# A change to a kernel

A Trainium2 kernel in raw Bass. Each change is traced through the code before it is run; then its result is given, and at the end why.

## The inputs

From the reference program:

~~~python
kernel_name = 'mk_decoder_postln_d1_seqx_r4_99ec3c'
~~~

The reference program's inputs, by name, type and shape:

~~~text
x: float32 [4, 1024, 256]
ctx_768: float32 [4, 64, 192]
mask_BxS2_bf1: bool [4, 64]
L0_attn_norm1_w: float32 [256]
L0_attn_norm2_w: float32 [256]
L0_attn_in_proj_w: float32 [1024, 256]
L0_attn_in_proj_b: float32 [1024]
L0_attn_conv_w: float32 [512, 1, 4]
L0_attn_conv_b: float32 [512]
L0_attn_x_proj_w: float32 [96, 512]
L0_attn_dt_proj_w: float32 [512, 64]
L0_attn_dt_proj_b: float32 [512]
L0_attn_A_log: float32 [512, 16]
L0_attn_D_ssm: float32 [512]
L0_attn_out_proj_w: float32 [256, 512]
L0_attn_out_proj_b: float32 [256]
L0_attn_proj_write_w: float32 [256, 256]
L0_attn_proj_read_w: float32 [256, 256]
L0_attn_decay: float32 []
L0_xattn_Wq: float32 [256, 256]
L0_xattn_Wk: float32 [192, 256]
L0_xattn_Wv: float32 [192, 256]
L0_xattn_Wo: float32 [256, 256]
L0_ffn_Wg: float32 [256, 8]
L0_ffn_bg: float32 [8]
L0_ffn_W1: float32 [8, 256, 1024]
L0_ffn_b1: float32 [8, 1024]
L0_ffn_W2: float32 [8, 1024, 256]
L0_ffn_b2: float32 [8, 256]
L0_ffn_gamma: float32 [256]
L0_ffn_beta: float32 [256]
~~~

## The kernel

This version passes the check below. Parts that the changes do not touch are left out, as marked.

~~~python
from contextlib import ExitStack
import numpy as np
import concourse.bass as bass
from concourse import mybir
ALU = mybir.AluOpType
ACT = mybir.ActivationFunctionType
AX = mybir.AxisListType
F32 = mybir.dt.float32
BF16 = mybir.dt.bfloat16
I32 = mybir.dt.int32
U32 = mybir.dt.uint32
U8 = mybir.dt.uint8
P = 128
# ... lines 14 to 20 left out
RING = 4
BANK = 512
def offsets(stages):
    at, first = 0, {}
    for name, count in stages:
        first[name] = at
        at += count
    return first, at
def decoder_layer(nc, x, ctxT, ctx_mask, norm1_w, norm2_w, in_wT, in_b, conv_w, conv_b, xp_wT, dt_wT, dt_b,
                  A_log, D_ssm, out_wT, out_b, write_wT, read_wT, decay, Wq, Wk, Wv, Wo,
                  Wg, bg, W1, b1, W2, b2, gamma, beta, out):
    B, T, D = x.shape
    DI = out_wT.shape[0]
    NS = A_log.shape[2]
    R = dt_wT.shape[0]
    TAPS = conv_w.shape[2]
    CD, M = ctxT.shape[1], ctxT.shape[2]
    HEADS = 16
    HD = D // HEADS
    E = Wg.shape[1]
    HID = W1.shape[2]
    TT = T // P
    KD = D // P
    KI = DI // P
    HALF = T // 2
    JT = HALF // P
# ... lines 47 to 49 left out
    NT = B * T // P
    CP = CD // 2
    VW = HD + 1
# ... lines 53 to 57 left out
    OFF_A, PER_A = offsets(SEQ_A)
    OFF_D, PER_D = offsets(SEQ_D)
    SETUP_D = 8
# ... lines 61 to 68 left out
    def bank_d(stage, j):
        return (OFF_D[stage] + j) % RING
    END_A, END_D = B * PER_A, SETUP_D + B * PER_D
# ... lines 72 to 77 stand in the diff
        def sb(name, shape, dt=F32):
            return ctx.enter_context(nc.sbuf_tensor(name, shape, dt))
        def sem(name):
            return ctx.enter_context(nc.semaphore(name))
        psA = ctx.enter_context(nc.psum_tensor("psA", [P, RING, BANK], F32))
        psD = ctx.enter_context(nc.psum_tensor("psD", [P, RING, BANK], F32))
        c_dram = nc.dram_tensor("c_dram", (2 * B * 2 * NS, T // 2), F32, kind="Internal").ap()
# ... lines 85 to 91 stand in the diff
        out_w_sb = sb("out_w_sb", [P, KI, D])
# ... lines 93 to 95 left out
        read_w_sb = sb("read_w_sb", [P, KD, D])
        wq_sb = sb("wq_sb", [P, KD, D])
        wo_sb = sb("wo_sb", [P, KD, D])
# ... lines 99 to 108 left out
        strip = sb("strip", [P, T])
        kT = sb("kT", [P, KD, B, M])
        vdup = sb("vdup", [P, B, D])
        eps_sb = sb("eps_sb", [P, 3])
# ... lines 113 to 129 left out
        tap_sum = sb("tap_sum", [P, 2, KI])
# ... lines 131 to 137 stand in the diff
            at[0] += n
            assert at[0] <= WORDS, at
            return arena[:, at[0] - n:at[0]]
        def by_token(words):
            return words.rearrange("p (t d) -> p t d", d=D)
        def by_ring(words):
            return words.rearrange("p (r t) -> p r t", t=HALF)
        def by_half(words):
            return words.rearrange("p (u r t) -> p u r t", u=2, t=HALF)
        xin = carve(2 * TT * D).rearrange("p (u t d) -> p u t d", u=2, d=D)
# ... lines 148 to 154 stand in the diff
        dt = by_half(carve(2 * KI * HALF))
        soft_e = by_ring(carve(KI * HALF))
        dtu = soft_e
        soft_ln_flat = carve(KI * HALF)
        soft_ln = by_ring(soft_ln_flat)
        unused = by_token(soft_ln_flat)
        series = by_ring(carve(2 * HALF))
# ... lines 162 to 171 stand in the diff
        y = y_flat.rearrange("p (u k t) -> p u k t", u=2, k=KI)
# ... lines 173 to 175 left out
        base = by_token(carve(TT * D))
# ... lines 177 to 187 left out
        vblk = carve(HEADS * VW).rearrange("p (q r d) -> p q r d", r=2, d=VW)
# ... lines 189 to 198 stand in the diff
        b2_sb = carve(2 * D).rearrange("p (u f) -> p u f", u=2)
# ... lines 200 to 211 stand in the diff
        logit, top, topf, sel1, sel2, sel, cum = (by_expert(small, n) for n in range(7))
        topi = by_expert(small, 7).bitcast(U32)
        place, total, weighed = (by_expert(small2, n) for n in range(3))
        rest = small2[:, 3 * NT * E:4 * NT * E].rearrange("p (k t) -> p k t", k=8)
        over = write_w_sb[:, 0, :].rearrange("p (e j) -> p e j", e=E)
        steps = write_w_sb[:, 1, :].rearrange("p (e j) -> p e j", e=E)
# ... lines 218 to 239 stand in the diff
        write_T = h_ring[:, 0, :].rearrange("p (k f) -> p k f", k=KD)
# ... lines 241 to 255 left out
        dve_full, dve_drained = sem("dve_full"), sem("dve_drained")
        consts_step = sem("consts_step")
        consts_ready = sem("consts_ready")
# ... lines 259 to 280 left out
        da_ready = sem("da_ready")
# ... lines 282 to 288 stand in the diff
        y_kept = sem("y_kept")
# ... lines 290 to 299 left out
        route_step = sem("route_step")
# ... lines 301 to 307 stand in the diff
        xs_loaded = sem("xs_loaded")
        w_ready = [sem("w_ready0"), sem("w_ready1")]
        tileT_full = sem("tileT_full")
        tileT_ready = sem("tileT_ready")
# ... lines 312 to 315 left out
        hidT_ready = sem("hidT_ready")
# ... lines 317 to 339 stand in the diff
        IN = [(-58, -58), (-55, -55), (-52, -52), (-49, -49)]
        TAP = [-57, -54, -51, -48]
# ... lines 342 to 348 stand in the diff
        SERIES = [-27, -26, -19, -18]
# ... lines 350 to 362 stand in the diff
                  ("xd", [XD], [XD_OUT], "act"), ("bcT", [(BCT, BCT)], [BCT_OUT], "act"),
                  ("z", [(t, t) for t in Z], Z_OUT, "act"), ("uT", [(t, t) for t in UT], UT_OUT, "act"),
# ... lines 365 to 371 stand in the diff
            bg_claim[name, i, j] = (bank, free_at[bank])
            assert free_at[bank] is None or free_at[bank][0] <= first + 1
# ... lines 374 to 384 left out
        def turns_of(c, table):
            found = [(item_for(c, t), j) for j, t in enumerate(table)]
            return [(i, j) for i, j in found if i is not None]
        def pieces_of(c, table):
            found = [(item_for(c, t), j, piece) for j, pair in enumerate(table) for piece, t in enumerate(pair)]
# ... lines 390 to 396 left out
        def alone(engine):
            engine.sem_inc(waits_passed, 1)
# ... lines 399 to 424 left out
        def heads_job(t):
# ... lines 426 to 433 stand in the diff
        block = ctx.enter_context(nc.Block())
        loads = [
# ... lines 436 to 455 left out
# ... lines 456 to 465 stand in the diff
            engine.dma_start(w2_sb[:, r, :, :], W2[one].rearrange("a (k p) f -> p (a k) f", p=P)).then_inc(w_ready[r], 16)
            engine.dma_start(b1_sb[:, r, :], b1[one, :].broadcast_to([P, HID])).then_inc(w_ready[r], 16)
            engine.dma_start(b2_sb[:, r, :], b2[one, :].broadcast_to([P, D])).then_inc(w_ready[r], 16)
# ... lines 469 to 472 left out
        def _(sp):
            sp.sem_inc(x2_stored, 16)
            for u in range(2):
                sp.dma_start(xin[:, u, :, :], x[u].rearrange("(t p) d -> p t d", p=P)).then_inc(x_loaded[u], 16)
            for dst, src in loads[0::2]:
                sp.dma_start(dst, src).then_inc(w_loaded, 16)
# ... lines 479 to 488 stand in the diff
# ... lines 489 to 548 left out
# ... lines 549 to 556 stand in the diff
            tiles = sp.value_load(bound[0:1, E:E + 1], min_val=FEWEST, max_val=TILES)
            with sp.Fori(0, tiles + 1) as i:
                sp.wait_ge(tileT_full, i + 2)
                sp.wait_ge(xs_loaded, i * 16 + 16)
                alone(sp)
# ... lines 562 to 574 stand in the diff
            pool.memset(pairmask[:, :], 1.0).then_inc(consts_step, 1)
            pool.memset(below[:, :], 1.0).then_inc(consts_step, 1)
            pool.iota(iota_i, pattern=[[1, T]], base=-1, channel_multiplier=-1).then_inc(consts_ready, 1)
            pool.iota(expert_i[:, :], pattern=[[1, E]], base=0, channel_multiplier=0).then_inc(consts_ready, 1)
            pool.wait_ge(consts_step, 4)
            pool.affine_select(out=below[:, :], in_=below[:, :], compare_op=ALU.is_ge, fill=0.0, base=-1,
                               pattern=[[1, P]], channel_multiplier=-1).then_inc(consts_ready, 1)
            pool.affine_select(out=ident[:, :], in_=ident[:, :], compare_op=ALU.not_equal, fill=1.0, base=0,
                               pattern=[[-1, P]], channel_multiplier=1).then_inc(consts_ready, 1)
            pool.affine_select(out=headmask[:, :], in_=headmask[:, :], compare_op=ALU.is_ge, fill=0.0, base=0,
                               pattern=[[-HD, 8]], channel_multiplier=1).then_inc(consts_step, 1)
            pool.wait_ge(consts_step, 5)
            pool.affine_select(out=headmask[:, :], in_=headmask[:, :], compare_op=ALU.is_ge, fill=0.0, base=HD - 1,
                               pattern=[[HD, 8]], channel_multiplier=-1).then_inc(consts_ready, 1)
            pool.affine_select(out=pairmask[:, 0:1], in_=pairmask[:, 0:1], compare_op=ALU.is_ge, fill=0.0,
                               base=M - 1, pattern=[[0, 1]], channel_multiplier=-1).then_inc(consts_ready, 1)
# ... lines 591 to 657 left out
            for b in range(B):
# ... lines 659 to 661 left out
                if b == 0:
                    pool.wait_ge(bg_by_dve, taken("mo", ITEMS - 1, JT - 1))
                pool.tensor_tensor(base[:, :, :], base[:, :, :], xin[:, u, :, :], ALU.add).then_inc(sum01, 1)
                pool.wait_ge(sum01, b + 1)
                pool.wait_ge(o2_again, b * 16 + 16)
# ... lines 667 to 677 stand in the diff
            pool.wait_ge(dve_drained, END_D + 7 + RING)
# ... lines 679 to 684 left out
            def keep_results(e):
                first, end = expert_tiles(pool, e)
                with pool.Fori(first, end) as i:
                    pool.wait_ge(xs_loaded, i * 16 + 16 * LEAD)
                    alone(pool)
                    pool.dma_start(token_now, token_of[:, bass.ds(i + LEAD, 1)]).then_inc(token_moved, 16)
# ... lines 691 to 700 stand in the diff
                    end = keep_results(pair * 2 + r)
                    pool.wait_ge(y_ready, end + 1)
# ... lines 703 to 715 stand in the diff
                act.dma_start(dst, src).then_inc(w_loaded, 16)
            act.sem_inc(act_drained, RING)
# ... lines 718 to 722 left out
            act.activation(lng[:, 2:3], lng[:, 1:2], ACT.Exp, scale=-1.0).then_inc(act_setup, 1)
# ... lines 724 to 751 left out
            def log_rms(i):
                act.wait_ge(squares, JT * (i + 1))
                act.activation(inv_rms[:, 0, :], mean_sq[:, :], ACT.Ln, scale=1.0 / D, bias=eps_sb[:, 0:1]).then_inc(inverse, 1)
            def find_rms(i):
# ... lines 756 to 758 left out
# ... lines 759 to 766 stand in the diff
# ... lines 767 to 771 left out
                act.activation(xm[:, f, :], psD[:, bg_bank("in", i, f), :], ACT.Identity,
                               scale=conv_w_sb[:, f, TAPS - 1:TAPS], bias=tap_bias[:, f:f + 1]).then_inc(tap0_ready, 1)
# ... lines 774 to 909 left out
            act.sem_inc(gelu_ready, 2)
            tile_turned(0)
            act.wait_ge(routed, 1)
            with act.Fori(0, E // 2) as pair:
                for r in range(2):
                    first, end = expert_tiles(act, pair * 2 + r)
                    gelu(first)
                    tile_turned(first + 1)
# ... lines 918 to 928 stand in the diff
                pe.wait_ge(act_drained, job + 1)
            def claim_d(job):
                pe.wait_ge(dve_drained, job + 1)
            def turn(b, stage, src, ready=None, first=0):
                for j in range(2 * KD):
                    k, half = j % KD, j // KD
                    if ready is not None and k == 0:
                        pe.wait_ge(ready, first + (half + 1) * JT)
# ... lines 937 to 941 left out
            def product(out_ap, pairs):
                for i, (lhs, rhs) in enumerate(pairs):
                    mm = pe.matmul(out_ap, lhs, rhs, start=i == 0, stop=i == len(pairs) - 1)
                return mm
# ... lines 946 to 977 left out
            def turn_y(i, j):
                pe.wait_ge(y_kept, (i + 1) * KI)
                claim_bg("turn", i, j)
# ... lines 981 to 995 stand in the diff
                        mm.then_inc(bg_full, 1)
            def turn_xn(i, k):
                pe.wait_ge(normed, (i + 1) * JT)
                claim_bg("xnT", i, k)
# ... lines 1000 to 1010 stand in the diff
                        mm.then_inc(bg_full, 1)
# ... lines 1012 to 1018 stand in the diff
# ... lines 1019 to 1048 left out
            def open_y(i, f):
                if i > 0:
                    pe.wait_ge(y_kept, (i - 1) * KI + f + 1)
                for j in range(JT):
                    mm = pe.matmul(psA[:, f, j * P:(j + 1) * P], xm[:, f, j * P:(j + 1) * P], diag_d[:, f, :],
                                   start=j == 0, stop=False, skip_group_check=True)
# ... lines 1055 to 1062 stand in the diff
                                   is_transpose=True, start=False, stop=n == NS - 1, skip_group_check=True)
                mm.then_inc(summed, 1)
            claim_a(job_a(0, "oT", 0) + RING - 1)
            claim_d(job_d(0, "mem", 0) + RING - 1)
            pe.wait_ge(diag_ready, KI)
# ... lines 1068 to 1073 stand in the diff
                    turn_y(i, j)
                for i, j, piece in pieces_of(c, MO):
# ... lines 1076 to 1247 left out
            with pe.Fori(0, E // 2) as pair:
                for r in range(2):
                    first, end = expert_tiles(pe, pair * 2 + r)
# ... lines 1251 to 1255 left out
                    with pe.Fori(first, end - 1) as i:
# ... lines 1257 to 1259 left out
                        turn_tile(i + 2)
# ... lines 1261 to 1266 stand in the diff
            def sum_halo(src, dst, ready):
# ... lines 1268 to 1270 left out
                for tap in range(1, TAPS - 1):
                    cols = TAPS - 1 - tap
                    dve.tensor_tensor(halo_tmp[:, tap - 1, :, 0:cols], src[:, :, tap:],
                                      conv_w_sb[:, :, tap:tap + 1].broadcast_to([P, KI, cols]), ALU.mult).then_inc(halo_ready, 1)
                for tap in range(1, TAPS - 1):
                    cols = TAPS - 1 - tap
                    dve.wait_ge(halo_ready, step + 2 + tap)
                    dve.tensor_tensor(dst[:, :, 0:cols], dst[:, :, 0:cols], halo_tmp[:, tap - 1, :, 0:cols], ALU.add)\
                       .then_inc(halo_ready, 1)
# ... lines 1280 to 1286 stand in the diff
            dve.tensor_scalar(lng[:, 4:5], lng[:, 0:1], -1.0, 0.0, ALU.mult, ALU.max).then_inc(dve_setup, 1)
            dve.wait_ge(act_setup, 4)
            dve.tensor_scalar(negA[:, :, :], alog_sb[:, :, :], -1.0, None, ALU.mult).then_inc(dve_setup, 1)
            dve.wait_ge(dve_setup, 3)
            dve.tensor_scalar(lng[:, 5:6], lng[:, 4:5], lng[:, 3:4], -1.0, ALU.add, ALU.mult).then_inc(dve_setup, 1)
            dve.tensor_scalar(mask_row[:, :, :], mask_u8[:, :, :], -1.0, -MASKED, ALU.add, ALU.mult).then_inc(dve_setup, 1)
# ... lines 1293 to 1514 left out
            def link(ins, wait=True):
                nonlocal route
                route += 1
                ins.then_inc(route_step, 1)
                if wait:
                    dve.wait_ge(route_step, route)
# ... lines 1521 to 1534 left out
            link(dve.reciprocal(rest[:, 3, :], rest[:, 2, :]))
            link(dve.tensor_tensor(rest[:, 4, :], rest[:, 1, :], rest[:, 3, :], ALU.mult))
# ... lines 1537 to 1543 stand in the diff
                   .then_inc(dve_drained, 1)
            dve.wait_ge(dve_drained, END_D + 6 + RING)
            for e in range(E):
                link(dve.tensor_tensor_scan(cum[:, :, e], ones[:, 0:NT], total[:, :, e], 0.0, ALU.mult, ALU.add),
                     wait=e == E - 1)
# ... lines 1549 to 1555 left out
            link(dve.tensor_copy(bound[:, 0:E], firsts), wait=False)
            link(dve.tensor_copy(bound[:, E:E + 1], ends[:, E - 1:E]), wait=False)
            link(dve.tensor_scalar(firsts, firsts, float(P), None, ALU.mult))
            link(dve.tensor_tensor(place, place, firsts.unsqueeze(1).broadcast_to([P, NT, E]), ALU.add))
# ... lines 1560 to 1566 stand in the diff
            link(dve.tensor_scalar(slot_hi, scaled, ROUNDER, None, ALU.subtract))
            link(dve.tensor_scalar(slot_lo, slot_hi, float(P), None, ALU.mult))
            link(dve.tensor_tensor(slot_lo, place_of, slot_lo, ALU.subtract))
            for c in range(2 * NT // 16):
                dve.tensor_tensor(one_lo[:, 16 * c:16 * c + 16, :], column.unsqueeze(1).broadcast_to([P, 16, P]),
# ... lines 1572 to 1581 stand in the diff
                dve.tensor_tensor(hid[:, n * BANK:(n + 1) * BANK], psD[:, n, :],
                                  b1_sb[:, r, n * BANK:(n + 1) * BANK], ALU.add).then_inc(hid_ready, 1)
            def copy_turned(i, d=0):
                for n in range(2):
                    dve.wait_ge(turn_full, i * 2 + (2 * d + n + 3))
# ... lines 1587 to 1595 stand in the diff
            dve.wait_ge(routed, 1)
            with dve.Fori(0, E // 2) as pair:
                for r in range(2):
                    first, end = expert_tiles(dve, pair * 2 + r)
                    dve.wait_ge(w_ready[r], pair * 64 + 64)
# ... lines 1601 to 1603 left out
                    with dve.Fori(first, end - 1) as i:
# ... lines 1605 to 1607 left out
# ... lines 1608 to 1650 stand in the diff
    def rows(v):
# ... lines 1652 to 1683 left out
~~~

## The check

Each version is built for the chip and then run in the instruction-level simulator with its race detector on. The run must end, and the outputs must be finite and agree with the reference within bounds. A version can fail by a data race, a semaphore race, a deadlock, NaN or inf, wrong values, a read of memory that it has not written, or a refusal by the build. The simulator fills memory that was never written with NaN and refuses most reads of bytes that still belong to an earlier tile. The race detector takes semaphore waits and drains, with what follows from them, as order. Queue order serves between TensorE's matmuls and transposes, except in the row-tile case below; on another engine it does not order a compute instruction's write after an earlier compute instruction's read, whatever the distance. It also counts as data races, when nothing orders them, two engines on one PSUM bank and 32-partition quadrant, reads included; two matmuls from different row tiles of one tiling mode into one bank and quadrant; and two Pool instructions in which different Q7 cores both read or both write the same 16 partitions, the cores being counted from each operand's start partition. A wait on an engine's compute instruction covers its earlier compute instructions. Most reads of SBUF or PSUM bytes last written under another tensor's name are refused, padding included.

## Change 1, to the kernel above

~~~diff
--- before.py
+++ after.py
@@ -72,6 +72,8 @@
     FEWEST = 2 * B * T // P
     TILES = FEWEST + 2 * E
     STEPS = B * T // P
+    FT = 4
+    FG = B * T // P // FT
     ROUNDER = 1.5 * 2.0 ** 23
     LEAD = 3
     with ExitStack() as ctx:
@@ -85,7 +87,7 @@
         o2_dram = nc.dram_tensor("o2_dram", (B, TT, P, D), F32, kind="Internal").ap()
         x1_dram = nc.dram_tensor("x1_dram", (B, TT, P, D), F32, kind="Internal").ap()
         x2_dram = nc.dram_tensor("x2_dram", (NT, P, D), F32, kind="Internal").ap()
-        ys_dram = nc.dram_tensor("ys_dram", (TILES * P, D), F32, kind="Internal").ap()
+        ys_dram = nc.dram_tensor("ys_dram", (1 + 2 * NT * P, D), F32, kind="Internal").ap()
         ident = sb("ident", [P, P])
         ones = sb("ones", [P, P])
         in_w_sb = sb("in_w_sb", [P, KD, 2 * DI])
@@ -131,7 +133,7 @@
         diag_d = sb("diag_d", [P, KI, P])
         mx = sb("mx", [P, 2, 8])
         rsum = sb("rsum", [P, 2, HEADS])
-        WORDS = 42008
+        WORDS = 41560
         arena = sb("arena", [P, WORDS])
         at = [0]
         def carve(n):
@@ -148,7 +150,6 @@
         gate = by_ring(carve(KI * HALF))
         yT_flat = carve(JT * DI)
         yT = yT_flat.rearrange("p (t d) -> p t d", d=DI)
-        zeros = yT_flat[:, 0:4 * D]
         xnT = by_half(carve(2 * KD * HALF))
         xm = by_ring(carve(KI * HALF))
         xd = carve(HALF)
@@ -162,10 +163,10 @@
         is_small = carve(KI * HALF // 4).bitcast(U8).rearrange("p (r t) -> p r t", r=KI)
         uT = carve(2 * JT * DI).rearrange("p (u j d) -> p u j d", u=2, j=JT)
         carve(14)
-        c_rows = by_ring(carve(2 * HALF))
+        c_rows = by_ring(carve(4 * HALF))
         carve(2)
-        da_ring = by_ring(carve(5 * HALF))
-        h_ring = by_ring(carve(12 * HALF))
+        da_ring = by_ring(carve(6 * HALF))
+        h_ring = by_ring(carve(8 * HALF))
         g_flat = carve(2 * JT * DI)
         g = g_flat.rearrange("p (u j d) -> p u j d", u=2, j=JT)
         y_flat = carve(2 * KI * P)
@@ -189,10 +190,12 @@
         o2 = by_token(carve(TT * D))
         at[0] = 0
         x2 = carve(NT * D).rearrange("p (t d) -> p t d", d=D)
-        ys = carve(TILES * D).rearrange("p (t d) -> p t d", d=D)
-        ys_flat = ys.rearrange("p t d -> p (t d)")
-        x2T = ys_flat[:, 0:NT * D].rearrange("p (k t) -> p k t", k=KD)
-        picked = ys_flat[:, 0:2 * NT * D].rearrange("p (r t d) -> p r t d", r=2, d=D)
+        work = carve(2 * NT * (P + TILES + LEAD))
+        x2T = work[:, 0:NT * D].rearrange("p (k t) -> p k t", k=KD)
+        pick = work[:, 0:4 * 2 * FT * D].rearrange("p (u r t d) -> p u r t d", u=4, r=2, d=D)
+        z = work[:, 8 * FT * D:12 * FT * D].rearrange("p (u t d) -> p u t d", u=4, d=D)
+        y_out = carve(D)
+        dg = carve(2 * 2 * FT * P).rearrange("p (u n c) -> p u n c", u=2, c=P)
         w1_sb = carve(2 * KD * HID).rearrange("p (u k f) -> p u k f", u=2, k=KD)
         w2_sb = carve(2 * KH * D).rearrange("p (u k f) -> p u k f", u=2, k=KH)
         b1_sb = carve(2 * HID).rearrange("p (u f) -> p u f", u=2)
@@ -200,12 +203,14 @@
         hidT = carve(HID).rearrange("p (k t) -> p k t", k=KH)
         tileT = carve(KD * P).rearrange("p (k t) -> p k t", k=KD)
         token_of = carve(TILES + LEAD).bitcast(U32)
-        one_lo = ys_flat[:, 0:2 * NT * P].rearrange("p (n c) -> p n c", c=P)
-        one_hi = ys_flat[:, 2 * NT * P:2 * NT * (P + TILES + LEAD)].rearrange("p (n c) -> p n c", c=TILES + LEAD)
+        pair_of = carve(TILES + LEAD).bitcast(U32)
+        pair_f, wrap = (carve(TILES + LEAD) for _ in range(2))
+        one_lo = work[:, 0:2 * NT * P].rearrange("p (n c) -> p n c", c=P)
+        one_hi = work[:, 2 * NT * P:2 * NT * (P + TILES + LEAD)].rearrange("p (n c) -> p n c", c=TILES + LEAD)
         small = in_w_sb[:, :, :].rearrange("p k f -> p (k f)")
         small2 = out_w_sb[:, :, :].rearrange("p k f -> p (k f)")
         tile_in, stage = write_w_sb[:, 0, :], write_w_sb[:, 1, :]
-        token_now = read_w_sb[:, 1, 0:1].bitcast(U32)
+        token_now, pair_now = (read_w_sb[:, 1, n:n + 1].bitcast(U32) for n in (0, 1))
         hid, act_hid = small[:, 0:HID], small[:, HID:2 * HID]
         def by_expert(words, n):
             return words[:, n * NT * E:(n + 1) * NT * E].rearrange("p (t e) -> p t e", e=E)
@@ -218,22 +223,21 @@
         steps_i = read_w_sb[:, 1, :].bitcast(I32).rearrange("p (e j) -> p e j", e=E)
         slot_hi, slot_lo, scaled = (top_words.rearrange("p t e -> p (t e)")[:, 0:2 * NT] for top_words in (top, topf, sel1))
         column_i, column = wq_sb[:, 0, 0:P].bitcast(I32), wq_sb[:, 1, 0:P]
-        token_i, token = wo_sb[:, 0, 0:NT].bitcast(I32), wo_sb[:, 1, 0:NT]
+        pair_i, pair_id = wo_sb[:, 0, 0:2 * NT].bitcast(I32), wo_sb[:, 1, 0:2 * NT]
         count = read_w_sb[:, 0, 0:E]
         ends = read_w_sb[:, 0, E:2 * E]
         firsts = read_w_sb[:, 0, 2 * E:3 * E]
         bound = sb("bound", [P, E + 1], I32)
-        slot = sb("slot", [P, 2, NT], U32)
         below = sb("below", [P, P])
         wg_sb = sb("wg_sb", [P, KD, E])
         bg_sb = sb("bg_sb", [P, E])
         expert_id = sb("expert_id", [P, E])
         expert_i = sb("expert_i", [P, E], I32)
-        gamma_sb, beta_sb = (strip[:, n * D:(n + 1) * D] for n in (1, 2))
-        fstats = strip[:, 0:12 * TT].rearrange("p (u t c) -> p u t c", u=2, c=6)
-        faggr = strip[:, 12 * TT:16 * TT].rearrange("p (u t c) -> p u t c", u=2, c=2)
-        frt = strip[:, 16 * TT:20 * TT].rearrange("p (u r t) -> p u r t", u=2, r=2)
-        acc = picked[:, 0]
+        gamma_sb = sb("gamma_sb", [P, D])
+        beta_sb = sb("beta_sb", [P, D])
+        fstats = strip[:, 0:24 * FT].rearrange("p (u t c) -> p u t c", u=4, c=6)
+        faggr = strip[:, 24 * FT:32 * FT].rearrange("p (u t c) -> p u t c", u=4, c=2)
+        frt, fnb = (strip[:, n * 4 * FT:(n + 1) * 4 * FT].rearrange("p (u t) -> p u t", u=4) for n in (8, 9))
         iota_i = base[:, 0:T // D, :].rearrange("p t d -> p (t d)").bitcast(I32)
         ctx_sb = g_flat[0:CP, 0:2 * B * 2 * M].rearrange("p (c b m) -> p c b m", c=2, b=B)
         wk_sb = g_flat[0:CP, 1024:1024 + 2 * D].rearrange("p (c d) -> p c d", c=2)
@@ -282,7 +286,7 @@
         dbu_full = sem("dbu_full")
         scanned = sem("scanned")
         c_stored = sem("c_stored")
-        c_loaded = [sem(f"c_loaded{q}") for q in range(2)]
+        c_loaded = [sem(f"c_loaded{q}") for q in range(4)]
         carried = sem("carried")
         c_weighed = sem("c_weighed")
         summed = sem("summed")
@@ -301,7 +305,6 @@
         gap_exp = sem("gap_exp")
         routed = sem("routed")
         steps_ready = sem("steps_ready")
-        xs_zeroed = sem("xs_zeroed")
         gathered = sem("gathered")
         token_moved = sem("token_moved")
         one_hot = sem("one_hot")
@@ -317,23 +320,28 @@
         y_full = sem("y_full")
         y_ready = sem("y_ready")
         y_stored = sem("y_stored")
-        picked_in = [sem(f"picked_in{q}") for q in range(B)]
+        pair_ready = sem("pair_ready")
+        y_free = sem("y_free")
+        pick_in = [sem(f"pick_in{q}") for q in range(4)]
+        dg_ready = sem("dg_ready")
+        combined = sem("combined")
+        beta_added = sem("beta_added")
+        fin_stats, inverted, fin_normed = ([sem(f"{name}{n}") for n in range(2)] for name in ("fin_stats", "inverted", "fin_normed"))
         x2_stored = sem("x2_stored")
         x2_first = sem("x2_first")
         x2_middle = sem("x2_middle")
         eps_ready = sem("eps_ready")
         expert_ready = sem("expert_ready")
-        fin_step = sem("fin_step")
-        norm_loaded = sem("norm_loaded")
-        fin_root = sem("fin_root")
-        stored = sem("stored")
+        fin_root = [sem("fin_root0"), sem("fin_root1")]
+        fin_sum = sem("fin_sum")
+        stored = [sem(f"stored{q}") for q in range(4)]
         waits_passed = sem("waits_passed")
-        CONSTS = 10
+        CONSTS = 9
         CHUNKS = NS * KI
         ITEMS = 16
         RUN = ITEMS * CHUNKS
         TAIL = 96
-        DA_SLOTS, H_SLOTS, C_SLOTS = 5, 12, 2
+        DA_SLOTS, H_SLOTS, C_SLOTS = 6, 8, 4
         FILL_BANKS = 2
         FILL_AHEAD, SUM_AFTER, DECAY_AHEAD, WEIGH_AFTER = 2, 6, 4, 4
         NORM, XNT, XNT_OUT = -63, [-61, -60], [-60, -59]
@@ -342,7 +350,7 @@
         CONV = [(-56, -55, -54), (-53, -52, -51), (-50, -49, -48), (-47, -46, -45)]
         HALO = -64
         SILU_CONV, SILU_GATE = -43, 85
-        XD, XD_OUT, BCT, BCT_OUT = (-41, -40), -39, -38, -37
+        XD, XD_OUT, BCT, BCT_OUT = (-41, -41, -40, -40), -39, -38, -37
         Z, Z_OUT = [-37, -35, -33, -31], [-36, -34, -32, -30]
         SMALL = [-34, -32, -30, -28]
         SLOPE, LOGS = [-33, -31, -23, -22], -28
@@ -350,13 +358,13 @@
         REPLACE, FINISH, TIMES = [-25, -24, -16, -15], [-23, -22, -13, -12], [-21, -20, -10, -9]
         UT, UT_OUT = [-19, -18, -9, -8], [-18, -17, -8, -7]
         SQUARE, RMS_LOG, RMS = [-120, -117, -114, -111], -92, -90
-        XB = 1
+        XB, OPEN = 1, [6, 7, 8, 9]
         GATE, GATE_OUT = [(58, 58), (60, 60), (61, 61), (62, 62)], [59, 61, 62, 63]
         KEEP_Y = [67, 68, 69, 70]
         TURN, TURN_OUT = [110, 113, 116, 119], [111, 114, 117, 120]
         MO, MO_OUT = [(114, 114), (117, 117), (120, 120), (123, 123)], [116, 119, 122, 125]
-        KEEP_O2 = [127, 131, 135, 139]
-        KEEP_X1, NEXT_X = 140, -43
+        KEEP_O2 = [t + 1 for t in MO_OUT]
+        KEEP_X1, NEXT_X = MO_OUT[-1] + 4, -43
         CONV_OUT = [taps[-1] for taps in CONV]
         STAGES = (("turn", [(t, t) for t in TURN], TURN_OUT, "dve"), ("mo", MO, MO_OUT, "dve"),
                   ("xnT", [(t, t) for t in XNT], XNT_OUT, "act"), ("in", IN, CONV_OUT, "dve"),
@@ -365,7 +373,7 @@
                   ("gate", GATE, GATE_OUT, "act"))
         bg_jobs = sorted((i * CHUNKS + first, i * CHUNKS + last, i * CHUNKS + outs[j], order, by, name, i, j)
                          for order, (name, turns, outs, by) in enumerate(STAGES)
-                         for j, (first, last) in enumerate(turns) for i in range(ITEMS))
+                         for j, (first, *_, last) in enumerate(turns) for i in range(ITEMS))
         bg_claim, free_at = {}, [None, None]
         for first, last, out_at, order, by, name, i, j in bg_jobs:
             bank = min((0, 1), key=lambda b: -1000 if free_at[b] is None else free_at[b][0])
@@ -426,8 +434,8 @@
             return order_a.index(("heads", t, 0))
         GAP_STEP = NT + 1
         SEL_STEP = GAP_STEP + NT + 4
-        FIN_NORM = 3 * TT + 1
-        FIN_PER = TT + TT + 2 * FIN_NORM + 3
+        def sums_of(grp, t):
+            return (psA if grp % 4 < 2 else psD)[:, grp % 2 * 2 + t // 2, t % 2 * D:(t % 2 + 1) * D]
         batch_order = [0, 1, 3, 2]
         turn_order = [(k, 2 * q + half) for q in batch_order for half in range(2) for k in range(KD)]
         assert CH == 2 * B and x2_out.offset == x2[:, NT - TT:NT, :].offset
@@ -456,10 +464,11 @@
             (wv_sb[:, :, :], Wv.rearrange("(c p) f -> p c f", p=CP)),
             (wg_sb[:, :, :], Wg.rearrange("(k p) f -> p k f", p=P)),
             (bg_sb[:, :], bg.rearrange("(a n) -> a n", a=1).broadcast_to([P, E])),
+            (gamma_sb[:, :], gamma.rearrange("(a n) -> a n", a=1).broadcast_to([P, D])),
+            (beta_sb[:, :], beta.rearrange("(a n) -> a n", a=1).broadcast_to([P, D])),
         ] + [(ctx_sb[:, :, b, r * M:(r + 1) * M], ctxT[b].rearrange("(c p) m -> p c m", p=CP))
              for b in range(B) for r in range(2)]
         LOADED = 16 * len(loads)
-        ZEROED = 16 * ((TILES - FEWEST) // 4)
         def load_expert(engine, e, r):
             one = bass.ds(e, 1)
             engine.dma_start(w1_sb[:, r, :, :], W1[one].rearrange("a (k p) f -> p (a k) f", p=P)).then_inc(w_ready[r], 16)
@@ -479,10 +488,6 @@
             def keep_x2(b):
                 sp.wait_ge(ln_done, b * (2 * TT) + 2 * TT)
                 sp.dma_start(x2_dram[bass.ds(b * TT, TT)].rearrange("t p d -> p t d"), x2_out).then_inc(x2_stored, 16)
-            sp.wait_ge(consts_ready, 1)
-            rows = ys_dram[FEWEST * P:TILES * P, :].rearrange("(p r) d -> p (r d)", p=P)
-            for c in range((TILES - FEWEST) // 4):
-                sp.dma_start(rows[:, c * 4 * D:(c + 1) * 4 * D], zeros[:, :]).then_inc(xs_zeroed, 16)
             def store_c(i):
                 sp.wait_ge(bg_by_act, taken("xd", i, 0))
                 sp.dma_start(c_dram[i * NS:(i + 1) * NS, :], xd[R + NS:R + 2 * NS, :]).then_inc(c_stored, 16)
@@ -549,8 +554,6 @@
             sp.wait_ge(ln_done, B * 2 * TT)
             sp.dma_start(x2[:, 2 * TT:3 * TT, :], x2_dram[2 * TT:3 * TT].rearrange("t p d -> p t d")).then_inc(x2_middle, 16)
             keep_x2(B - 1)
-            for dst, src in ((gamma_sb, gamma), (beta_sb, beta)):
-                sp.dma_start(dst, src.rearrange("(a n) -> a n", a=1).broadcast_to([P, D])).then_inc(norm_loaded, 16)
             sp.wait_ge(routed, 1)
             sp.wait_ge(gathered, 16)
             sp.dma_start(tile_in, stage).then_inc(xs_loaded, 16)
@@ -562,13 +565,26 @@
                 sp.wait_ge(gathered, i * 16 + 32)
                 sp.dma_start(tile_in, stage).then_inc(xs_loaded, 16)
             out_v = out.rearrange("b (t p) d -> p (b t) d", p=P)
-            for q in range(B):
-                sp.wait_ge(fin_step, FIN_PER * (q + 1))
-                sp.dma_start(out_v[:, q * TT:(q + 1) * TT, :], acc[:, q * TT:(q + 1) * TT, :]).then_inc(stored, 16)
-            sp.wait_ge(stored, 16 * B)
+            pairs = ys_dram[1:1 + 2 * NT * P, :].rearrange("(r grp t p) d -> grp r p t d", r=2, t=FT, p=P)
+            def load_pairs(grp):
+                if grp >= 4:
+                    sp.wait_ge(combined, grp - 3)
+                for r in range(2):
+                    sp.dma_start(pick[:, grp % 4, r, :, :], pairs[grp, r]).then_inc(pick_in[grp % 4], 16)
+            def store_out(grp):
+                sp.wait_ge(fin_normed[1], FT * (grp + 1))
+                sp.dma_start(out_v[:, grp * FT:(grp + 1) * FT, :], z[:, grp % 4, :, :]).then_inc(stored[grp % 4], 16)
+            sp.wait_ge(y_free, tiles + 1)
+            alone(sp)
+            for grp in range(FG + 6):
+                if grp < FG:
+                    load_pairs(grp)
+                if 0 <= grp - 6:
+                    store_out(grp - 6)
+            for q in range(4):
+                sp.wait_ge(stored[q], 16 * (FG // 4))
         @block.gpsimd
         def _(pool):
-            pool.memset(zeros[:, :], 0.0).then_inc(consts_ready, 1)
             pool.memset(ident[:, :], 0.0).then_inc(consts_step, 1)
             pool.memset(ones[:, :], 1.0).then_inc(consts_ready, 1)
             pool.memset(headmask[:, :], 1.0 / float(HD) ** 0.5).then_inc(consts_step, 1)
@@ -667,11 +683,11 @@
                 pool.tensor_tensor(base[:, :, :], base[:, :, :], o2[:, :, :], ALU.add).then_inc(base_ready, 1)
                 pool.wait_ge(base_ready, b * 2 + 1)
                 pool.tensor_scalar(base[:, :, :], base[:, :, :], SHRINK, 1.0, ALU.mult, ALU.mult).then_inc(base_ready, 1)
-            pool.wait_ge(xs_zeroed, ZEROED)
             pool.wait_ge(ln_done, B * 2 * TT)
             pool.iota(steps_i, pattern=[[0, E], [P, STEPS]], base=0, channel_multiplier=0).then_inc(steps_ready, 1)
             pool.iota(column_i, pattern=[[1, P]], base=0, channel_multiplier=0).then_inc(steps_ready, 1)
-            pool.iota(token_i, pattern=[[P, NT]], base=0, channel_multiplier=1).then_inc(steps_ready, 1)
+            pool.iota(pair_i, pattern=[[P, 2 * NT]], base=1, channel_multiplier=1).then_inc(steps_ready, 1)
+            pool.sem_inc(y_free, 1)
             for e in range(2):
                 load_expert(pool, e, e)
             pool.wait_ge(x2_stored, 16 * (B + 1))
@@ -691,10 +707,14 @@
                     pool.wait_ge(token_moved, i * 16 + 16)
                     alone(pool)
                     pool.indirect_dma_start(stage, None, x2_rows, bass.IndirectOffsetOnAxis(token_now, 0)).then_inc(gathered, 16)
+                    pool.wait_ge(pair_ready, i + 1)
+                    alone(pool)
                     pool.wait_ge(y_ready, i + 2)
                     alone(pool)
-                    pool.dma_start(ys_dram[bass.ds(i * P, P), :], ys[:, bass.ds(i, 1), :].rearrange("p o d -> p (o d)"))\
-                        .then_inc(y_stored, 16)
+                    pool.indirect_dma_start(ys_dram, bass.IndirectOffsetOnAxis(pair_now, 0), y_out, None).then_inc(y_stored, 16)
+                    pool.wait_ge(y_stored, i * 16 + 16)
+                    alone(pool)
+                    pool.sem_inc(y_free, 1)
                 return end
             with pool.Fori(0, E // 2 - 1) as pair:
                 for r in range(2):
@@ -703,13 +723,22 @@
                     alone(pool)
                     load_expert(pool, pair * 2 + (r + 2), r)
             for e in range(E - 2, E):
-                tiles = keep_results(e)
-            pool.wait_ge(y_stored, tiles * 16)
-            alone(pool)
-            for t in range(NT):
-                for r in range(2):
-                    pool.indirect_dma_start(picked[:, r, t, :], None, ys_dram, bass.IndirectOffsetOnAxis(slot[:, r, t:t + 1], 0))\
-                        .then_inc(picked_in[t // TT], 16)
+                keep_results(e)
+            def diagonals(grp):
+                if grp >= 2:
+                    pool.wait_ge(combined, grp - 1)
+                for t in range(FT):
+                    for r in range(2):
+                        pool.tensor_scalar(dg[:, grp % 2, 2 * t + r, :], ident[:, :], rest[:, 3 + r, FT * grp + t:FT * grp + t + 1],
+                                           1.0, ALU.mult, ALU.mult).then_inc(dg_ready, 1)
+            for grp in range(2):
+                diagonals(grp)
+            for grp in range(FG):
+                pool.wait_ge(combined, grp + 1)
+                rows = x2[:, FT * grp:FT * (grp + 1), :]
+                pool.tensor_tensor(rows, rows, beta_sb[:, :].unsqueeze(1).broadcast_to([P, FT, D]), ALU.add).then_inc(beta_added, 1)
+                if grp + 2 < FG:
+                    diagonals(grp + 2)
         @block.scalar
         def _(act):
             for dst, src in loads[1::2]:
@@ -759,8 +788,6 @@
                 act.activation(inv_rms[:, 1, :], inv_rms[:, 0, :], ACT.Exp, scale=-0.5).then_inc(inverse, 1)
             def keep_y(i, f):
                 act.wait_ge(summed, (i + 1) * CHUNKS - KI + f + 1)
-                if i == 0 and f == 0:
-                    act.wait_ge(xs_zeroed, ZEROED)
                 act.activation(yT[:, :, f * P:(f + 1) * P], psA[:, f, :].rearrange("p (t c) -> p t c", t=JT), ACT.Copy)\
                    .then_inc(y_kept, 1)
             def last_tap(i, f):
@@ -918,11 +945,27 @@
                     with act.Fori(first, end - 1) as i:
                         gelu(i, 1)
                         tile_turned(i + 2)
-            for q in range(B):
-                for r in range(2):
-                    act.wait_ge(fin_step, FIN_PER * q + 2 * TT + r * (FIN_NORM + 3) + 2 * TT)
-                    act.activation(frt[:, q % 2, r, :], faggr[:, q % 2, :, 1], ACT.Sqrt, bias=eps_sb[:, 0:1])\
-                       .then_inc(fin_root, 1)
+            def find_root(grp, n):
+                u = 2 * n + grp % 2
+                act.wait_ge(fin_stats[n], 2 * FT * (grp + 1))
+                act.activation(frt[:, u, :], faggr[:, u, :, 1], ACT.Sqrt, bias=eps_sb[:, 0:1]).then_inc(fin_root[n], 1)
+            def norm(grp, n):
+                u = 2 * n + grp % 2
+                act.wait_ge(inverted[n], 2 * (grp + 1))
+                if n == 0 and grp >= 4:
+                    act.wait_ge(stored[grp % 4], 16 * (grp // 4))
+                for t in range(FT):
+                    act.activation(z[:, grp % 4, t, :], sums_of(grp, t) if n == 0 else z[:, grp % 4, t, :], ACT.Identity,
+                                   scale=frt[:, u, t:t + 1], bias=fnb[:, u, t:t + 1]).then_inc(fin_normed[n], 1)
+            for grp in range(FG + 1):
+                if grp < FG:
+                    find_root(grp, 0)
+                if grp >= 1:
+                    find_root(grp - 1, 1)
+                if grp < FG:
+                    norm(grp, 0)
+                if grp >= 1:
+                    norm(grp - 1, 1)
         @block.tensor
         def _(pe):
             def claim_a(job):
@@ -981,15 +1024,13 @@
                 for f in range(KI):
                     mm = pe.transpose(psD[:, bg_bank("turn", i, j), f * P:(f + 1) * P], yT[:, j, f * P:(f + 1) * P], ident[:, :])
                 mm.then_inc(bg_full, 1)
-            def part(pair, piece, count):
-                if pair[0] == pair[1]:
-                    return range(count if piece == 0 else 0)
-                return range(piece * count // 2, (piece + 1) * count // 2)
+            def part(piece, turns, count):
+                return range(piece * count // len(turns), (piece + 1) * count // len(turns))
             def leave(i, j, piece):
                 if piece == 0:
                     claim_bg("mo", i, j)
                     pe.wait_ge(bg_by_dve, taken("turn", i, j))
-                for f in part(MO[j], piece, KI):
+                for f in part(piece, MO[j], KI):
                     mm = pe.matmul(psD[:, bg_bank("mo", i, j), 0:D], y[:, j % 2, f, :], out_w_sb[:, f, :],
                                    start=f == 0, stop=f == KI - 1)
                     if f == KI - 1:
@@ -1000,11 +1041,11 @@
                 for t in range(JT):
                     mm = pe.transpose(psD[:, bg_bank("xnT", i, k), t * P:(t + 1) * P], xn[:, t, k * P:(k + 1) * P], ident[:, :])
                 mm.then_inc(bg_full, 1)
-            def project_in(name, i, f, column, pair, piece):
+            def project_in(name, i, f, column, turns, piece):
                 if piece == 0:
                     pe.wait_ge(bg_by_act, taken("xnT", i, KD - 1))
                     claim_bg(name, i, f)
-                for k in part(pair, piece, KD):
+                for k in part(piece, turns, KD):
                     mm = pe.matmul(psD[:, bg_bank(name, i, f), :], in_w_sb[:, k, column * P:(column + 1) * P], xnT[:, i % 2, k, :],
                                    start=k == 0, stop=k == KD - 1)
                     if k == KD - 1:
@@ -1012,7 +1053,7 @@
             def project_x(i, piece):
                 if piece == 0:
                     claim_bg("xd", i, 0)
-                for k in part(XD, piece, KI):
+                for k in part(piece, XD, KI):
                     pe.wait_ge(xm_ready, i * KI + k + 1)
                     mm = pe.matmul(psD[0:R + 2 * NS, bg_bank("xd", i, 0), :], xp_w_sb[:, k, :], xm[:, k, :],
                                    start=k == 0, stop=k == KI - 1)
@@ -1055,8 +1096,6 @@
                 mm.then_inc(opened, 1)
             def add_y(c):
                 q, n, f = chunk(c)
-                if n == 0:
-                    open_y(q, f)
                 pe.wait_ge(c_weighed, c + 1)
                 for j in range(JT):
                     mm = pe.matmul(psA[:, f, j * P:(j + 1) * P], h_ring[:, c % H_SLOTS, j * P:(j + 1) * P], ident[:, :],
@@ -1068,6 +1107,8 @@
             for c in range(-2 * CHUNKS, RUN + TAIL):
                 if 0 <= c + FILL_AHEAD < RUN:
                     fill(c + FILL_AHEAD)
+                for i, f in turns_of(c, OPEN):
+                    open_y(i, f)
                 if 0 <= c - SUM_AFTER < RUN:
                     add_y(c - SUM_AFTER)
                 for i, j in turns_of(c, TURN):
@@ -1261,6 +1302,16 @@
                         second_product(i, r)
                     turn_hidden(end, -1)
                     second_product(end, r, -1)
+            for grp in range(FG):
+                pe.wait_ge(pick_in[grp % 4], 32 * (grp // 4 + 1))
+                pe.wait_ge(dg_ready, 2 * FT * (grp + 1))
+                if grp >= 4:
+                    pe.wait_ge(fin_normed[0], FT * (grp - 3))
+                for t in range(FT):
+                    mm = product(sums_of(grp, t), [(dg[:, grp % 2, 2 * t, :], pick[:, grp % 4, 0, t, :]),
+                                                 (dg[:, grp % 2, 2 * t + 1, :], pick[:, grp % 4, 1, t, :]),
+                                                 (ident[:, :], x2[:, FT * grp + t, :])])
+                mm.then_inc(combined, 1)
         @block.vector
         def _(dve):
             dve.sem_inc(dve_drained, RING)
@@ -1280,7 +1331,7 @@
             dve.memset(eps_sb[:, 0:1], EPS).then_inc(eps_ready, 1)
             dve.memset(eps_sb[:, 1:2], EPS * SHRINK ** 2).then_inc(eps_ready, 1)
             dve.memset(eps_sb[:, 2:3], SQUARE_SHIFT).then_inc(eps_ready, 1)
-            dve.wait_ge(consts_ready, 4)
+            dve.wait_ge(consts_ready, 3)
             dve.tensor_scalar(strip[:, :], iota_i, 0.0, None, ALU.max).then_inc(dve_setup, 1)
             dve.tensor_copy(expert_id[:, :], expert_i[:, :]).then_inc(expert_ready, 1)
             dve.wait_ge(w_loaded, LOADED)
@@ -1537,7 +1588,7 @@
             dve.wait_ge(steps_ready, 3)
             link(dve.tensor_copy(steps, steps_i))
             link(dve.tensor_copy(column, column_i), wait=False)
-            link(dve.tensor_copy(token, token_i))
+            link(dve.tensor_copy(pair_id, pair_i))
             for j, dst in enumerate((place, total)):
                 dve.wait_ge(dve_full, END_D + 5 + j)
                 dve.tensor_copy(dst.rearrange("p t e -> p (t e)"), psD[:, (END_D + 4 + j) % RING, 0:NT * E])\
@@ -1560,7 +1611,7 @@
             for r, which in enumerate((sel1, sel2)):
                 link(dve.tensor_tensor(weighed, which, place, ALU.mult))
                 link(dve.tensor_reduce(rest[:, 5 + r, :], weighed, AX.X, ALU.add))
-            dve.tensor_copy(slot[:, :, :], rest[:, 5:7, :]).then_inc(routed, 1)
+            dve.sem_inc(routed, 1)
             place_of = rest[:, 5:7, :].rearrange("p r t -> p (r t)")
             link(dve.tensor_scalar(scaled, place_of, 1.0 / P, -(P - 1) / (2.0 * P), ALU.mult, ALU.add))
             link(dve.tensor_scalar(scaled, scaled, ROUNDER, None, ALU.add))
@@ -1572,10 +1623,14 @@
                                   slot_lo[:, 16 * c:16 * c + 16].unsqueeze(2).broadcast_to([P, 16, P]), ALU.is_equal)\
                    .then_inc(one_hot, 1)
                 for n in range(16 * c, 16 * c + 16):
-                    dve.tensor_scalar(one_hi[:, n, :], column[:, 0:TILES + LEAD], slot_hi[:, n:n + 1], token[:, n % NT:n % NT + 1],
+                    dve.tensor_scalar(one_hi[:, n, :], column[:, 0:TILES + LEAD], slot_hi[:, n:n + 1], pair_id[:, n:n + 1],
                                       ALU.is_equal, ALU.mult).then_inc(one_hot, 1)
             dve.wait_ge(dve_full, END_D + 7)
-            dve.tensor_copy(token_of, psD[:, (END_D + 6) % RING, 0:TILES + LEAD]).then_inc(dve_drained, 1)
+            found = psD[:, (END_D + 6) % RING, 0:TILES + LEAD]
+            link(dve.tensor_scalar(pair_f, found, 1.0, 0.0, ALU.subtract, ALU.max), wait=False)
+            link(dve.tensor_scalar(wrap, found, NT * P + 0.5, -float(NT * P), ALU.is_gt, ALU.mult), wait=False)
+            link(dve.tensor_copy(pair_of, found))
+            dve.tensor_tensor(token_of, pair_f, wrap, ALU.add).then_inc(dve_drained, 1)
             def add_b1(i, r, n, d=0):
                 dve.wait_ge(gelu_ready, i * 2 + (2 * d + n + 1))
                 dve.wait_ge(hid_full, i * 2 + (2 * d + n + 1))
@@ -1587,9 +1642,10 @@
                     dve.tensor_copy(hidT[:, 4 * n:4 * n + 4, :].rearrange("p k t -> p (k t)"), psA[:, 1 + n, :])\
                        .then_inc(hidT_ready, 1)
             def add_b2(i, r, d=0):
+                dve.wait_ge(y_free, i + (d + 1))
+                dve.tensor_copy(pair_now, pair_of[:, bass.ds(i + d, 1)]).then_inc(pair_ready, 1)
                 dve.wait_ge(y_full, i + (d + 1))
-                dve.tensor_tensor(ys[:, bass.ds(i + d, 1), :].rearrange("p o d -> p (o d)"), psD[:, 2, 0:D],
-                                  b2_sb[:, r, :], ALU.add).then_inc(y_ready, 1)
+                dve.tensor_tensor(y_out, psD[:, 2, 0:D], b2_sb[:, r, :], ALU.add).then_inc(y_ready, 1)
             dve.sem_inc(hid_ready, 2)
             dve.sem_inc(hidT_ready, 4)
             dve.sem_inc(y_ready, 1)
@@ -1608,43 +1664,39 @@
                         add_b2(i, r)
                     copy_turned(end, -1)
                     add_b2(end, r, -1)
-            n = 0
-            def fin(ins):
-                nonlocal n
-                n += 1
-                ins.then_inc(fin_step, 1)
-            def norm(q, r):
-                for t in range(TT):
-                    fin(dve.bn_stats(fstats[:, q % 2, t, :], acc[:, q * TT + t, :]))
-                dve.wait_ge(fin_step, n)
-                for t in range(TT):
-                    fin(dve.bn_aggr(faggr[:, q % 2, t, :], fstats[:, q % 2, t, :]))
-                dve.wait_ge(fin_root, 2 * q + r + 1)
-                fin(dve.reciprocal(frt[:, q % 2, r, :], frt[:, q % 2, r, :]))
-                dve.wait_ge(fin_step, n)
-                for t in range(TT):
-                    fin(dve.tensor_scalar(acc[:, q * TT + t, :], acc[:, q * TT + t, :], faggr[:, q % 2, t, 0:1],
-                                          frt[:, q % 2, r, t:t + 1], ALU.subtract, ALU.mult))
-                dve.wait_ge(fin_step, n)
-            for q in range(B):
-                rows = acc[:, q * TT:(q + 1) * TT, :]
-                dve.wait_ge(picked_in[q], 2 * TT * 16)
-                for r in range(2):
-                    for t in range(q * TT, (q + 1) * TT):
-                        fin(dve.scalar_tensor_tensor(acc[:, t, :], picked[:, r, t, :], rest[:, 3 + r, t:t + 1],
-                                                     (x2 if r == 0 else acc)[:, t, :], op0=ALU.mult, op1=ALU.add))
-                    dve.wait_ge(fin_step, n)
-                norm(q, 0)
-                if q == 0:
-                    dve.wait_ge(norm_loaded, 32)
-                fin(dve.tensor_tensor(rows, rows, gamma_sb[:, :].unsqueeze(1).broadcast_to([P, TT, D]), ALU.mult))
-                dve.wait_ge(fin_step, n)
-                fin(dve.tensor_tensor(rows, rows, beta_sb[:, :].unsqueeze(1).broadcast_to([P, TT, D]), ALU.add))
-                dve.wait_ge(fin_step, n)
-                fin(dve.tensor_tensor(rows, rows, x2[:, q * TT:(q + 1) * TT, :], ALU.add))
-                dve.wait_ge(fin_step, n)
-                norm(q, 1)
-                assert n == FIN_PER * (q + 1)
+            def find_stats(grp, n):
+                u = 2 * n + grp % 2
+                for t in range(FT):
+                    dve.bn_stats(fstats[:, u, t, :], sums_of(grp, t) if n == 0 else z[:, grp % 4, t, :]).then_inc(fin_stats[n], 1)
+                dve.wait_ge(fin_stats[n], 2 * FT * grp + FT)
+                for t in range(FT):
+                    dve.bn_aggr(faggr[:, u, t, :], fstats[:, u, t, :]).then_inc(fin_stats[n], 1)
+            def invert(grp, n):
+                u = 2 * n + grp % 2
+                dve.wait_ge(fin_root[n], grp + 1)
+                dve.reciprocal(frt[:, u, :], frt[:, u, :]).then_inc(inverted[n], 1)
+                dve.wait_ge(inverted[n], 2 * grp + 1)
+                dve.scalar_tensor_tensor(fnb[:, u, :], faggr[:, u, :, 0], -1.0, frt[:, u, :], op0=ALU.mult, op1=ALU.mult)\
+                   .then_inc(inverted[n], 1)
+            def add_x2(grp):
+                rows = z[:, grp % 4, :, :]
+                dve.wait_ge(fin_normed[0], FT * (grp + 1))
+                dve.tensor_tensor(rows, rows, gamma_sb[:, :].unsqueeze(1).broadcast_to([P, FT, D]), ALU.mult).then_inc(fin_sum, 1)
+                dve.wait_ge(fin_sum, 2 * grp + 1)
+                dve.wait_ge(beta_added, grp + 1)
+                dve.tensor_tensor(rows, rows, x2[:, FT * grp:FT * (grp + 1), :], ALU.add).then_inc(fin_sum, 1)
+                dve.wait_ge(fin_sum, 2 * grp + 2)
+            for grp in range(FG + 1):
+                if grp < FG:
+                    dve.wait_ge(combined, grp + 1)
+                    find_stats(grp, 0)
+                if grp >= 1:
+                    add_x2(grp - 1)
+                    find_stats(grp - 1, 1)
+                if grp < FG:
+                    invert(grp, 0)
+                if grp >= 1:
+                    invert(grp - 1, 1)
 def _layouts(np, a):
     def vec(v):
         return v.reshape(-1, 128).T
~~~

### Trace

1. Hunks in order.
- Adds `FT = 4`, `FG`.
- `ys_dram` gets `1 + 2*NT*P` rows; `WORDS` becomes 41560; `zeros` goes.
- `c_rows` 2→4, `da_ring` 5→6, `h_ring` 12→8 rows.
- `ys` is replaced by `work` (`x2T`, `pick`, `z`, `one_lo`, `one_hi`), `y_out`, `dg`, `pair_of`, `pair_f`, `wrap`; `pair_now` sits beside `token_now`.
- `pair_i`/`pair_id` replace `token`; `slot` goes; `gamma_sb`, `beta_sb` become tensors in `loads`; four-slot statistics in `strip`.
- Semaphores: `xs_zeroed`, `norm_loaded`, `fin_step`, `picked_in` go; `pair_ready`, `y_free`, `pick_in`, `dg_ready`, `combined`, `beta_added`, `fin_*`, `inverted`, four `stored` and four `c_loaded` come.
- `CONSTS` 9, slot counts, `XD` in four pieces, `OPEN`, `KEEP_O2`, `KEEP_X1`.
- `sums_of` maps groups onto `psA` and `psD`.
- SP: `load_pairs`, `store_out`. Pool: scatter, `diagonals`, beta add. ACT: `find_root`, `norm`. PE: `part`, `open_y` moved, final products. DVE: index arithmetic, `add_b2`, final statistics.

2. Sizes. `batch_order` gives B = 4; `psA[:, f, :]` split by JT gives HALF = 512, so T = 1024, NT = 32, FG = 8. Two sums per bank give D = 256, and `steps` holds E × 32 = 256 words, so E = 8 and TILES = 80. `work` is 64 × 211 = 13504 words; `pick` ends at 8192, `z` at 12288: both fit. SBUF: arena −448, `slot` −64, gamma and beta +512 words, net zero. The rings shrink by 512 words, which covers the smaller `WORDS`. The carves behind the `x2_out.offset` assert are left out.

3. Removed blocks. The waits on `xs_zeroed` (Pool, ACT) and SP's `consts_ready, 1` guarded only `zeros`. `consts_ready` now counts `ones` and two iotas to 3, matching DVE's new wait. `dve.sem_inc(routed, 1)` follows a `link` wait on the last reduce, which covers the earlier `bound` copies.

4. Scan schedule. `add_y(c - 6)` met `n == 0` at c = 6..9 for f = 0..3; `OPEN = [6, 7, 8, 9]` places `open_y` just before it in the same turn. `part` with equal turns gives k 0 then k 1 in one turn; for `XD`, k = 0,1 at −41 and 2,3 at −40, as before. The users of `C_SLOTS`, `KEEP_O2` and `KEEP_X1`, and the users of `H_SLOTS` other than `add_y`, are left out.

5. Indices. `pair_id[n] = 1 + 128n + p` with n = r·32 + t, the order of `place_of`. found = 4096 gives token 4095; found = 4097 gives 4096 − 4096 = 0; an empty slot gives token 0 and dump row 0. `pairs` skips row 0 and reads (r, grp, t, p), the same order. The Trainium skill, "DMA: Bandwidth & Descriptors", states that indices must be unique within one DMA and that a repeated one keeps one writer's data; here only row 0 repeats, the empty slots of a tile all carry token 0's result, so its writers agree, and nothing reads it. `token_of` reads `pair_f` and `wrap` after the third `link` wait.

6. Scatter loop. `y_free` starts at 1. Tile 0: DVE waits 1, writes `pair_now` and `y_out`; Pool waits `pair_ready` 1 and `y_ready` 2, scatters, waits `y_stored` 16, raises `y_free` to 2. Tile i + 1 overwrites both buffers only after that. A cycle? Pool trip i − 1 needs `xs_loaded` (i + 2)·16, that is SP trip i, `tileT_full` i + 2, a turn PE issues before `second_product(i)`. No cycle appears. SP's `wait_ge(y_free, tiles + 1)` is met after the last scatter, so every pair row is written before `load_pairs`.

7. Final groups, SBUF. `pick[grp % 4]` is reloaded after `combined` grp − 3, and PE waits 32, then 64. `dg[grp % 2]` is rewritten after `combined` grp − 1. Pool writes `x2` rows after `combined` grp + 1; DVE reads them after `beta_added`. `norm(4, 0)` waits `stored[0]` 16; SP issues that store after load 6, which needs only `combined` 3. `find_root(grp, 1)` overwrites `frt` read by `norm(grp - 2, 1)` on the same engine: it waits `fin_stats[1]`, raised after `add_x2(grp)` waited for `norm(grp, 0)`, which ACT issued later than that read. The n = 0 slots, `fnb`, `faggr` and `fstats` close through `fin_normed[0]` and `fin_root` alike. The arithmetic equals the old tail: weighted pair plus `x2`, norm, gamma, `x2 + beta`, norm.

8. Final groups, PSUM among themselves. Group 0 takes `psA` 0–1, group 1 `psA` 2–3, groups 2 and 3 `psD` 0–3. Sums t = 0 and 1 share a bank, but each three-matmul group ends before the next `start`; the Trainium skill, "PSUM — Partial Sum Buffer", states that a start clears bits and not data. DVE reads after `combined`, ACT after `inverted`, and PE rewrites after `fin_normed[0]` for grp ≥ 4.

9. Final groups against the expert loop. The old tail never touched PSUM; the new one writes all eight banks. Are the last expert-loop readers ordered before groups 0–3? DVE: PE waits `pick_in` ← `y_free` tiles + 1 ← `y_stored` ← `y_ready` of the last `add_b2`, which covers `add_b1` and `copy_turned`. ACT: its last trip, i = end − 2, runs `gelu(i, 1)` and then `tile_turned(i + 2)`, that is `tile_turned(tiles)`, the evacuation of PE's `turn_tile(i + 2)`. A PE transpose lands in PSUM, so this step reads some bank. After it PE runs only `turn_hidden(end, -1)` and `second_product(end, r, -1)`, which need the gelu issued before that read. No first product exists for tile `tiles`. The bodies of `tile_turned`, `turn_tile` and `turn_hidden` are left out.

10. The printed waits of groups 0–3 are `pick_in` and `dg_ready`. `pick_in` leads back through SP (`tileT_full`, `xs_loaded`, `gathered`, `y_free`) to PE, Pool and DVE; `dg_ready` leads to Pool and `combined`. The first wait on ACT, `fin_normed[0]`, stands under `if grp >= 4`. No new line waits on `tileT_ready`. Whichever bank holds the turned tile, one of groups 0–3 writes it with no printed order after ACT's read. The Trainium skill, "PSUM — Partial Sum Buffer", says to guard by bank and quadrant, so disjoint columns do not excuse it.

11. Weighing. Counts, indices, space and the tail's own pipeline close on printed lines. One gap stays open: PE's new writes in `product(sums_of(grp, t), ...)` against ACT's surplus `tile_turned(tiles)`, present on every schedule because it is a missing edge. The retuned scan constants run earlier but most of their users are left out, so they rank lower. The forecast is a data race on a PSUM bank at the start of the final groups.

Verdict before the run: it fails with a data race (chance of passing: 36 in 100).

### Result

The version failed with a data race.

~~~text
PsumBankConflict: PSUM bank conflict (core 0): PE WRITE(psA) and the earlier Activation READ(psA) both use PSUM bank 0, partitions 0-31, and nothing orders them: the earlier instruction is Activation instruction #3009 and engine PE is only synchronized with Activation instructions through #3008.
Prior Instruction I-10977 : ACT Activation wait:S[tileT_full]>=R[Activation_tmp_10974] out=[dt.float32@arena_set+35776:[[41560, 128], [1, 256]]] in=[dt.float32@psA_set:[[2048, 128], [1, 256]], 0, 1, 0] func=ActivationFunctionType.Copy  update:S[tileT_ready]++1
Current Instruction I-26747 :  PE Matmult wait:S[dg_ready]>=8 out=[dt.float32@psA_set:[[2048, 128], [1, 256]]] in=[dt.float32@arena_set+8192:[[41560, 128], [1, 256]], dt.float32@arena_set+21952:[[41560, 128], [1, 128]]] start_tensor_calc=True stop_tensor_calc=False tile_size=(128, 128) tile_position=(0, 0) 
~~~

## Trying a fix

Steps 9 and 10 found this: ACT #3009, `in=psA_set` bank 0 raising `tileT_ready`, is the surplus `tile_turned(tiles)`; the PE write behind `dg_ready>=8` is group 0's first product, synchronized only through #3008. The initial count of `tileT_ready` is unprinted, so an ACT marker supplies the missing edge.

~~~diff
--- before.py
+++ after.py
@@ -326,4 +326,5 @@
         dg_ready = sem("dg_ready")
         combined = sem("combined")
+        banks_left = sem("banks_left")
         beta_added = sem("beta_added")
         fin_stats, inverted, fin_normed = ([sem(f"{name}{n}") for n in range(2)] for name in ("fin_stats", "inverted", "fin_normed"))
@@ -958,4 +959,5 @@
                     act.activation(z[:, grp % 4, t, :], sums_of(grp, t) if n == 0 else z[:, grp % 4, t, :], ACT.Identity,
                                    scale=frt[:, u, t:t + 1], bias=fnb[:, u, t:t + 1]).then_inc(fin_normed[n], 1)
+            act.activation(wrap[:, 0:1], eps_sb[:, 0:1], ACT.Copy).then_inc(banks_left, 1)
             for grp in range(FG + 1):
                 if grp < FG:
@@ -1303,4 +1305,5 @@
                     turn_hidden(end, -1)
                     second_product(end, r, -1)
+            pe.wait_ge(banks_left, 1)
             for grp in range(FG):
                 pe.wait_ge(pick_in[grp % 4], 32 * (grp // 4 + 1))
~~~

The marker completes after every ACT read of the expert loop, and PE waits for it once, so all groups are covered. It writes the spent first word of `wrap`, whose last DVE read precedes `dve_drained`, awaited by Pool before the gathers that lead to ACT's last turn. It needs nothing from the final products, so no cycle, and no space. The main risk is a second fault in the tail or the left-out scan code. Chance of passing: 82 in 100.

The patched version passed the check.

The run confirms that the `banks_left` edge closes the reported conflict and that no second fault stops the check; the patched version was not run on a chip. The patch cures the fault. It costs one semaphore and one small ACT instruction. No printed line shows another place that needs the same edge.

## Why change 1 failed

The deciding rule comes from the message and the check: two engines on one PSUM bank and quadrant need an order, reads included. In the passing kernel the surplus copy was safe because the tail ran without PE.

On a chip an overlap would raise `PSUM_COLLISION`, but a scatter and a load lie before the product, so overlap is unlikely (not run).

The trace in hindsight. Steps 9 and 10 decided it, and both findings hold: the surplus turn on ACT, and the missing wait for groups 0–3. Two details are false, and neither changes the result. Step 9's list of what PE still runs omits `second_product(i, r)`, which follows `turn_tile(i + 2)` in the last trip. Step 3 says that the waits on `xs_zeroed` guarded only `zeros`, but Pool's wait also ordered the zero fill of `ys_dram` before Pool's stores into it; that fill is removed with the wait. Step 9 rested on left-out bodies and could not name the bank; the message gives `psA` bank 0, and its offsets confirm the sizes of step 2. Steps 2 and 4 left the `x2_out.offset` assert and the retuned scan constants open; the patched version keeps them unchanged and passes, which settles both for the check.

To carry over. When a change makes PE write PSUM banks after a pipelined loop, list each other engine's last access to each of those banks, read or write, including the look-ahead step whose result nobody consumes. Find the wait, or the chain of waits, that orders each such access before the first new matmul into the same bank and quadrant.
